# A change to a kernel

A Trainium2 kernel in raw Bass for eight cores. Each change is traced through the code before it is run; then its result is given, and at the end why.

## The inputs

From the reference program:

~~~python
kernel_name = 'mk_sandwich_d1_jaxref_1024_83c07e'
def setup_inputs(seed: int = 0):
    np.random.seed(seed)
    _w = jnp.asarray
    def _L0_attn_setup():
        import jax, jax.numpy as jnp
        import numpy as np
        D_MODEL = 1024
        NUM_HEADS = 16
        WINDOW = 128
        DISP = WINDOW // 2
        SHIFTED = True
        NEG = -9000000000000000.0
        def _create_mask(w):
            m = np.ones((w, w), dtype=np.float32)
            m[:DISP, -DISP:] = 0.0
            m[-DISP:, :DISP] = 0.0
            return jnp.asarray(m)
        key = jax.random.key(seed)
        ks = jax.random.split(key, 5)
        b, s, d = (4, 8192, D_MODEL)
        sc = 1.0 / np.sqrt(d)
        return {'x': jax.random.normal(ks[0], (b, s, d), jnp.float32), 'w_qkv': jax.random.normal(ks[1], (d, 3 * d), jnp.float32) * sc, 'b_qkv': jax.random.normal(ks[2], (3 * d,), jnp.float32) * 0.02, 'w_o': jax.random.normal(ks[3], (d, d), jnp.float32) * sc, 'b_o': jax.random.normal(ks[4], (d,), jnp.float32) * 0.02}
    _L0_attn_in = _L0_attn_setup()
    def _L0_ffn_setup():
        import jax, jax.numpy as jnp
        import numpy as np
        B, S, D = (2, 2048, 1024)
        I = 512
        E = 16
        TOP_K = 2
        def _mlp(x, wg, wu, wd):
            return jnp.einsum('bsi,id->bsd', jax.nn.silu(x @ wg) * (x @ wu), wd)
        key = jax.random.key(seed)
        ks = jax.random.split(key, 10)
        sc_d = 1.0 / np.sqrt(D)
        sc_i = 1.0 / np.sqrt(I)
        return {'x': jax.random.normal(ks[0], (B, S, D), dtype=jnp.float32), 'gate_w': jax.random.normal(ks[1], (D, E), dtype=jnp.float32) * sc_d, 'gate_b': jnp.zeros((E,), dtype=jnp.float32), 'shared_wg': jax.random.normal(ks[2], (D, I), dtype=jnp.float32) * sc_d, 'shared_wu': jax.random.normal(ks[3], (D, I), dtype=jnp.float32) * sc_d, 'shared_wd': jax.random.normal(ks[4], (I, D), dtype=jnp.float32) * sc_i, 'experts_wg': jax.random.normal(ks[5], (E, D, I), dtype=jnp.float32) * sc_d, 'experts_wu': jax.random.normal(ks[6], (E, D, I), dtype=jnp.float32) * sc_d, 'experts_wd': jax.random.normal(ks[7], (E, I, D), dtype=jnp.float32) * sc_i}
    _L0_ffn_in = _L0_ffn_setup()
    _d = {
        "L0_attn_x": _L0_attn_in["x"],
        "L0_attn_w_qkv": _L0_attn_in["w_qkv"],
        "L0_attn_b_qkv": _L0_attn_in["b_qkv"],
        "L0_attn_w_o": _L0_attn_in["w_o"],
        "L0_attn_b_o": _L0_attn_in["b_o"],
        "L0_ffn_gate_w": _L0_ffn_in["gate_w"],
        "L0_ffn_gate_b": _L0_ffn_in["gate_b"],
        "L0_ffn_shared_wg": _L0_ffn_in["shared_wg"],
        "L0_ffn_shared_wu": _L0_ffn_in["shared_wu"],
        "L0_ffn_shared_wd": _L0_ffn_in["shared_wd"],
        "L0_ffn_experts_wg": _L0_ffn_in["experts_wg"],
        "L0_ffn_experts_wu": _L0_ffn_in["experts_wu"],
        "L0_ffn_experts_wd": _L0_ffn_in["experts_wd"],
    }
    _x0 = _d["L0_attn_x"]
    _d["L0_attn_x"] = jax.random.normal(jax.random.fold_in(jax.random.key(seed), 1), (8, 4096, 1024), dtype=_x0.dtype)
    del _x0
    return _d
~~~

## The kernel

This version passes the check below. Parts that the changes do not touch are left out, as marked.

~~~python
from contextlib import ExitStack
import numpy as np
import concourse.bass as bass
import concourse.mybir as mybir
F32 = mybir.dt.float32
HALF = mybir.dt.float16
I32 = mybir.dt.int32
U8 = mybir.dt.uint8
NPHALF = np.float16
AF = mybir.ActivationFunctionType
ALU = mybir.AluOpType
AX = mybir.AxisListType
D = 1024
NE = 16
DI = 512
NQ = 2
ST = 128 * NQ
NSEG = 2 * NQ
NSLOT = 4
NCH = 24
NX = 7
GB = 4
C_REV, C_THR, C_LOW = 0, 16, 48
NCF = 304
NJ = 80
NOH = 6
OB = 4
WBLOCKS = (0, 2, 1, 3, 4, 5)
NWST = 4
SH_SLOT = (NE + 1) % NSLOT
NYB = 5
NXB = 6
NOB = 3
def build(ntok):
    nc = bass.Bass("TRN2", target_bir_lowering=False)
    NT = ntok // 128
    NG = NT // NQ
    NTILE = 2 * NT + NE - 1
    NSTEP = NTILE - NSLOT + 1
    NPT = NT - 2 * NQ
    NSB = 16
    EARLY = [0, 2, 0, 4, 0, 6] + [4 * (gi % 2) for gi in range(6, NSB)]
    NSH = NT
    xh = nc.dram_tensor("x", [ntok, D], F32, kind="ExternalInput")
    wqkv = nc.dram_tensor("wqkv", [6, 128, 8, 512], F32, kind="ExternalInput")
    wo = nc.dram_tensor("wo", [128, 8, D], F32, kind="ExternalInput")
    gatew = nc.dram_tensor("gatew", [D, NE], F32, kind="ExternalInput")
    swg = nc.dram_tensor("swg", [128, 8 * DI], F32, kind="ExternalInput")
    swu = nc.dram_tensor("swu", [128, 8 * DI], F32, kind="ExternalInput")
    swd = nc.dram_tensor("swd", [128, 4 * D], F32, kind="ExternalInput")
    ewg = nc.dram_tensor("ewg", [NE, 128, 8 * DI], F32, kind="ExternalInput")
    ewu = nc.dram_tensor("ewu", [NE, 128, 8 * DI], F32, kind="ExternalInput")
    ewd = nc.dram_tensor("ewd", [NE, 128, 4 * D], F32, kind="ExternalInput")
    bqk = nc.dram_tensor("bqk", [128, 16], F32, kind="ExternalInput")
    bvcol = nc.dram_tensor("bvcol", [128, 8], F32, kind="ExternalInput")
    borow = nc.dram_tensor("borow", [1, D], F32, kind="ExternalInput")
    gbrow = nc.dram_tensor("gbrow", [1, NE], F32, kind="ExternalInput")
    consth = nc.dram_tensor("consth", [128, 512 + ntok // 128], HALF, kind="ExternalInput")
    constf = nc.dram_tensor("constf", [128, NCF], F32, kind="ExternalInput")
    outh = nc.dram_tensor("out", [ntok, D], F32, kind="ExternalOutput")
    x2h = nc.dram_tensor("x2h", [ntok, D], F32)
    z2h = nc.dram_tensor("z2h", [ntok, D], HALF)
    yh = nc.dram_tensor("yh", [NTILE * 128, D], F32)
    scr = nc.dram_tensor("scr", [NE + 1, 128, NCH * 512], HALF)
# ... lines 65 to 68 left out
    def sb(name, shape, dt, stack=ctx):
        return stack.enter_context(nc.sbuf_tensor(name, shape, dt))
    def sem(name):
        return ctx.enter_context(nc.semaphore(name))
# ... lines 73 to 126 left out
    rr = sb("rr", [128, 8], F32, ctx_a)
    glr = sb("glr", [128, 2, GB * NQ, NE], F32, ctx_a)
    gl = sb("gl", [128, GB * NQ, NE], F32, ctx_a)
    ge = sb("ge", [128, GB * NQ, NE], F32, ctx_a)
    m1 = sb("m1", [128, GB * NQ], F32, ctx_a)
    m2 = sb("m2", [128, GB * NQ], F32, ctx_a)
    mi = sb("mi", [128, GB * NQ], F32, ctx_a)
    den = sb("den", [128, GB * NQ], F32, ctx_a)
    cnt = sb("cnt", [128, NT, NE], HALF, ctx_a)
    cum = sb("cum", [128, NT + 1, NE], HALF, ctx_a)
# ... lines 137 to 186 left out
    psa = ctx.enter_context(nc.psum_tensor("PSA", [128, 8, 512], F32))
    PS = psa.ap()
    PSH = psa.ap().bitcast(HALF)
# ... lines 190 to 242 left out
    s_t2 = sem("s_t2")
    s_gl = sem("s_gl")
    s_z2 = sem("s_z2")
    s_yfm = sem("s_yfm")
# ... lines 247 to 256 left out
    s_ptev = sem("s_ptev")
    s_x2 = sem("s_x2")
    s_glb = sem("s_glb")
    s_cnt = sem("s_cnt")
# ... lines 261 to 274 left out
    def kpf(s):
        return s.rearrange("(k p) f -> p k f", p=128)
    def flat(t):
        return t.rearrange("p a b -> p (a b)")
    def rows(dram, t, n):
        return dram[128 * t:128 * (t + n), :].rearrange("(q p) d -> p q d", p=128)
    def n_of(j, ring):
        return j // ring + 1
    def prog_gpsimd(gp):
# ... lines 284 to 293 left out
        def convert(e, lo, src):
            return gp.dma_start(out=scr[e][:, lo:lo + 4096].rearrange("p (a f) -> p a f", f=2048),
                                in_=src.rearrange("p (a f) -> p a f", f=2048))
# ... lines 297 to 299 left out
        for e in range(NE):
            s_conv = s_conv0 if e < NSLOT else s_conv1
            if e == NE - 2:
                gp.wait_ge(s_shw, 16)
            elif e == NE - 1:
                gp.wait_ge(s_w0[0], 16)
            elif e >= 1:
                gp.wait_ge(s_x2, NQ * e)
            convert(e, 0, ewg[e]).then_inc(s_conv, 16)
            convert(e, 4096, ewu[e]).then_inc(s_conv, 16)
# ... lines 310 to 321 left out
        def fetch(t):
            gp.indirect_dma_start(
                out=y1b[:, t % NYB, :], out_offset=None, in_=yh[:, :],
                in_offset=bass.IndirectOffsetOnAxis(ap=posi[:, 0, t:t + 1], axis=0)).then_inc(s_y1[t % NYB], 16)
            gp.indirect_dma_start(
                out=y2b[:, t % NYB, :], out_offset=None, in_=yh[:, :],
                in_offset=bass.IndirectOffsetOnAxis(ap=posi[:, 1, t:t + 1], axis=0)).then_inc(s_y2[t % NYB], 16)
# ... lines 329 to 338 left out
    def prog_sync(sp):
        def load_x(t):
            sp.dma_start(out=xr[:, t % NX, :], in_=xh[128 * t:128 * (t + 1), :]
                         ).then_inc(s_x[t % NX], 16)
        def load_w(b):
            if b >= NWST:
                sp.wait_ge(s_wcd, b - NWST + 1)
                sp.wait_ge(s_wca, b - NWST + 1)
            sp.dma_start(out=wst[:, b % NWST, :, :], in_=wqkv[WBLOCKS[b]]
                         ).then_inc(s_wst[b % NWST], 16)
# ... lines 349 to 365 left out
        def z1_transpose(t):
            g, q = t // NQ, t % NQ
            sp.wait_ge(s_z1, t + 1)
            if g >= 2:
                sp.wait_ge(s_v, 4 * (g - 1))
            else:
                sp.wait_ge(s_wcd, 6)
                sp.wait_ge(s_wca, 6)
            sp.dma_start_transpose(out=z1_fm[g % 2][:, :, 128 * q:128 * q + 128],
                                   in_=z1_tm[:, q, :]).then_inc(s_z1d[q], 16)
        for t in range(NQ, 3 * NQ):
            z1_transpose(t)
        for t in range(NT):
# ... lines 379 to 383 left out
            if t == NT - NQ:
                sp.wait_ge(s_conv0, 16 * 3 * NSLOT)
                sp.dma_start(out=wslot[:, 1, :].bitcast(HALF), in_=scr[0]).then_inc(s_w0[0], 16)
            sp.wait_ge(s_x2, t + 1)
            sp.dma_start(out=x2h[128 * t:128 * (t + 1), :], in_=xr[:, t % NX, :]
                         ).then_inc(s_x2st[t % 4], 16)
# ... lines 390 to 396 left out
            if t + NX < NT:
                sp.wait_ge(s_x2st[t % 4], 16 * n_of(t, 4))
                load_x(t + NX)
            if t % NQ == NQ - 1 and t + 3 * NQ < NT:
                for q in range(NQ):
                    z1_transpose(t + 2 * NQ + 1 + q)
# ... lines 403 to 442 left out
        def load_x2(t):
            sp.dma_start(out=x2b[:, t % NXB, :], in_=x2h[128 * t:128 * (t + 1), :]
                         ).then_inc(s_x2l[t % NXB], 16)
# ... lines 446 to 455 left out
    def prog_tensor(pe):
        def mm8(out, lhs, rhs):
            last = None
            for kc in range(8):
                last = pe.matmul(out, lhs(kc), rhs(kc), start=(kc == 0), stop=(kc == 7))
            return last
        def z1_tr(t):
            pe.wait_ge(s_z1, t + 1)
            if t == 0:
                pe.wait_ge(s_cst, 32)
            else:
                pe.wait_ge(s_z1fm, t)
            for c in range(8):
                last = pe.transpose(PSH[:, 4, 128 * c:128 * c + 128],
                                    z1_tm[:, t % 2, 128 * c:128 * c + 128], ids)
            last.then_inc(s_tr1, 1)
        def qk(g, c):
            if c == 0 and g == 0:
                pe.wait_ge(s_z1fm, NQ)
            elif c == 0:
                for q in range(NQ):
                    pe.wait_ge(s_z1d[q], 16 * g)
            if c >= 2:
                pe.wait_ge(s_qkev, 16 * g + 2 * c - 2)
            elif g >= 1:
                pe.wait_ge(s_vev, 4 * (g - 1) + 3 + c)
            for which in range(2):
                off = 1024 * which + 128 * c
                last = mm8(PS[:, c % 2, ST * which:ST * which + ST],
                           lambda kc: wqkv_sb[:, kc, off:off + 128], lambda kc: z1_fm[g % 2][:, kc, :])
            last.then_inc(s_qk, 1)
        def v_half(g, vi):
            half, q = vi // 2, vi % 2
            if vi < 2:
                pe.wait_ge(s_qkev, 16 * g + 14 + 2 * vi)
            else:
                pe.wait_ge(s_vev, 4 * g + vi - 1)
            mm8(PS[:, vi % 2, :], lambda kc: z1_fm[g % 2][:, kc, 128 * q:128 * q + 128],
                lambda kc: wqkv_sb[:, kc, 2048 + 512 * half:2048 + 512 * half + 512]
                ).then_inc(s_v, 1)
        def scores(g, p):
            pe.wait_ge(s_qkev, 16 * g + 4 * p + 4)
            if 4 * g + p >= 2:
                pe.wait_ge(s_sub, 4 * g + p - 1)
            b = 2 + p % 2
            for ci in range(2):
                c = 2 * p + ci
                for s in range(NSEG):
                    o = ST * ci + 64 * s
                    pe.matmul(PS[0:64, b, o:o + 64],
                              qf[0:64, c, 64 * s:64 * s + 64], kf[0:64, c, 64 * s:64 * s + 64],
                              start=True, stop=True, tile_position=(0, 0))
                    last = pe.matmul(PS[64:128, b, o:o + 64],
                                     qf[64:128, c, 64 * s:64 * s + 64],
                                     kf[64:128, c, 64 * s:64 * s + 64],
                                     start=True, stop=True, tile_position=(64, 64))
            last.then_inc(s_s, 1)
        def p_tr(g, p):
            pe.wait_ge(s_p, 4 * g + p + 1)
            if g == NG - 1 and p == 3:
                pe.wait_ge(s_yfm, 1)
            elif 4 * g + p >= 1:
                pe.wait_ge(s_ptev, 4 * g + p)
            else:
                pe.wait_ge(s_z1fm, NQ)
            for blk in range(4):
                last = pe.transpose(PSH[:, 4, 128 * blk:128 * blk + 128],
                                    psb[:, p % 2, 128 * blk:128 * blk + 128], ids)
            last.then_inc(s_pt, 1)
        def pv(g, p, parity):
            if parity == 0:
                pe.wait_ge(s_ptev, 4 * g + p + 1)
                if p == 0:
                    pe.wait_ge(s_vev, 4 * (g + 1))
                if 4 * g + p >= 1:
                    pe.wait_ge(s_of, 4 * g + p)
            else:
                pe.wait_ge(s_pva, 4 * g + p + 1)
            for ci in range(2):
                c = 2 * p + ci
                for s in range(parity, NSEG, 2):
                    tq = s // 2
                    for hp in range(2):
                        last = pe.matmul(
                            PS[64 * hp:64 * hp + 64, 5, ST * ci + 64 * s:ST * ci + 64 * s + 64],
                            vt[64 * parity:64 * parity + 64, tq,
                               128 * c + 64 * hp:128 * c + 64 * hp + 64],
                            pts[64 * parity:64 * parity + 64, p % 2,
                                ST * ci + 128 * tq + 64 * hp:ST * ci + 128 * tq + 64 * hp + 64],
                            start=True, stop=True, tile_position=(64 * parity, 64 * hp))
            last.then_inc(s_pva if parity == 0 else s_pv, 1)
        def out_proj(t, jh):
            g, q = t // NQ, t % NQ
            bank = 6 if t + 1 < NT else 2
            if jh == 0:
                pe.wait_ge(s_of, 4 * (g + 1))
                if t == 0:
                    pe.wait_ge(s_bob, 1)
                elif t + 1 < NT:
                    pe.wait_ge(s_x2, t)
                else:
                    pe.wait_ge(s_sh, 2)
                if q == 0 and g >= 1:
                    pe.wait_ge(s_gl, g)
            pe.matmul(PS[:, bank + jh, :], esel[:, :], bobs[:, 512 * jh:512 * jh + 512],
                      start=True, stop=False)
            for c in range(8):
                last = pe.matmul(PS[:, bank + jh, :], of[:, c, 128 * q:128 * q + 128],
                                 wo_sb[:, c, 512 * jh:512 * jh + 512], start=False,
                                 stop=(c == 7))
            if jh == 1:
                last.then_inc(s_wo, 1)
        def z2_tr(t):
            pe.wait_ge(s_z2, t + 1)
            g, q = t // NQ, t % NQ
            bank = 4 if t + NQ < NT else 7
            if g + 1 < NG:
                pe.wait_ge(s_ptev, 4 * (g + 1) + 3 + q)
            elif q == 0:
                pe.wait_ge(s_x2, t + 1)
            else:
                pe.wait_ge(s_yfm, t - NPT)
            for c in range(8):
                last = pe.transpose(PSH[:, bank, 128 * c:128 * c + 128],
                                    z2_tm[:, t % 2, 128 * c:128 * c + 128], ids)
            last.then_inc(s_tr2, 1)
        def gate(g):
            if NQ * g < NPT:
                for q in range(NQ):
                    pe.wait_ge(s_z2d[q], 16 * (g + 1))
            else:
                pe.wait_ge(s_yfm, NQ * (g + 1) - NPT)
            pe.wait_ge(s_x2, NQ * (g + 1))
            if g == 0:
                pe.wait_ge(s_gw, 16)
            for q in range(NQ):
                t = NQ * g + q
                last = mm8(PS[:, 6, NE * q:NE * q + NE],
                           lambda kc: z2_fm[:, t // 4, kc, 128 * (t % 4):128 * (t % 4) + 128],
                           lambda kc: gatew_sb[:, kc, :])
            last.then_inc(s_gate, 1)
        z1_tr(0)
        z1_tr(1)
        def have_w(n):
            pe.wait_ge(s_wcd, n)
            pe.wait_ge(s_wca, n)
        have_w(2)
        for c in range(4):
            qk(0, c)
        have_w(4)
        for c in range(4, 8):
            qk(0, c)
        have_w(5)
        v_half(0, 0)
        v_half(0, 1)
        have_w(6)
        v_half(0, 2)
        v_half(0, 3)
        def shared_up(gi, slot, bank, halves=(0, 1)):
            sg, i = gi // 4, gi % 4
            for which in halves:
                base = 8192 * which + 256 * i
                last = mm8(PS[:, bank + which, :],
                           lambda k: wslot[:, slot, base + 1024 * k:base + 1024 * k + 256].bitcast(HALF),
                           lambda k: z2_fm[:, sg, k, :])
            if 1 in halves:
                last.then_inc(s_su, 1)
        def shared_early(gi, halves=(0, 1)):
            if gi == 0:
                pe.wait_ge(s_vev, 4 * NG)
                pe.wait_ge(s_shw, 16)
            elif EARLY[gi] in EARLY[:gi]:
                pe.wait_ge(s_sh, gi - EARLY[gi - 1::-1].index(EARLY[gi]))
            elif EARLY[gi] == 2:
                pe.wait_ge(s_sub, 4 * NG)
            elif EARLY[gi] == 4:
                pe.wait_ge(s_of, 4 * NG)
                pe.wait_ge(s_yfm, NT - NQ - NPT)
            else:
                pe.wait_ge(s_gl, NG)
                pe.wait_ge(s_yfm, NT - NPT)
            shared_up(gi, 0, EARLY[gi], halves)
        for i in range(NG + 1):
            now, nxt, prv = i < NG, i + 1 < NG, i >= 1
            a = NQ * (i - 1)
            if not now:
                break
            if now:
                scores(i, 0)
                scores(i, 1)
            if prv:
                out_proj(a, 0)
                out_proj(a, 1)
            if now:
                p_tr(i, 0)
            if nxt:
                qk(i + 1, 0)
                qk(i + 1, 1)
            if now:
                scores(i, 2)
                pv(i, 0, 0)
            if nxt:
                qk(i + 1, 2)
            if now:
                pv(i, 0, 1)
            if prv:
                out_proj(a + 1, 0)
            if now:
                p_tr(i, 1)
            if prv:
                out_proj(a + 1, 1)
            if i + 1 == NG:
                shared_early(0)
            if now:
                scores(i, 3)
                pv(i, 1, 0)
            if nxt:
                qk(i + 1, 3)
            if now:
                pv(i, 1, 1)
            if nxt:
                qk(i + 1, 4)
            if now:
                p_tr(i, 2)
            if i + 1 == NG:
                shared_early(1)
            if nxt:
                qk(i + 1, 5)
            if now:
                pv(i, 2, 0)
            if i + 1 == NG:
                z2_tr(a)
            if nxt:
                qk(i + 1, 6)
            if now:
                pv(i, 2, 1)
                p_tr(i, 3)
            if nxt:
                qk(i + 1, 7)
            if now:
                pv(i, 3, 0)
            if nxt:
                v_half(i + 1, 0)
            if now:
                pv(i, 3, 1)
            if i + 1 == NG:
                z2_tr(a + 1)
            if nxt:
                v_half(i + 1, 1)
                v_half(i + 1, 2)
                v_half(i + 1, 3)
            if prv:
                gate(i - 1)
            if i == 0:
                pe.wait_ge(s_bvm, 1)
                pe.wait_ge(s_wo_ld, 16)
                for jh in range(2):
                    last = mm8(PS[:, 6 + jh, :], lambda c: bvm[:, c, :],
                               lambda c: wo_sb[:, c, 512 * jh:512 * jh + 512])
                last.then_inc(s_bmm, 1)
        out_proj(NT - 2, 0)
        out_proj(NT - 2, 1)
        out_proj(NT - 1, 0)
        out_proj(NT - 1, 1)
        shared_early(2)
        shared_early(3)
        z2_tr(NT - 2)
        shared_early(4, (0,))
        z2_tr(NT - 1)
        shared_early(4, (1,))
        gate(NG - 1)
        shared_early(5)
        pe.wait_ge(s_cnt, NG // GB + 1)
        pe.matmul(PS[:, 2, :], ustr, flat(cnt[:, :, :]), start=True, stop=False)
        pe.matmul(PS[:, 2, :], ones, flat(cum[:, 0:NT, :]), start=False, stop=True)
        pe.matmul(PS[:, 3, 0:NE], ones, cum[:, NT, :], start=True, stop=True).then_inc(s_rank, 1)
        def token_of_row(n):
            pe.wait_ge(s_oh, n + 1)
            for q in range(OB):
                t = (OB * n + q) % NT
                lhs = oh_row[:, n % NOH, q, :]
                last = pe.matmul(PS[:, 6, 0:NJ], lhs, oh_val[:, n % NOH, q, :],
                                 start=(OB * n + q == 0), stop=(OB * n + q == 2 * NT - 1))
                if t >= 16:
                    last = pe.matmul(PS[:, 7, 0:NJ], lhs, oh_til[:, n % NOH, q, :],
                                     start=(OB * n + q == 16), stop=(OB * n + q == 2 * NT - 1))
            last.then_inc(s_ix, 1)
        for gi in range(6, NSB):
            shared_early(gi)
            if 9 <= gi <= 13:
                for n in range(3 * (gi - 9), 3 * (gi - 8)):
                    token_of_row(n)
            if gi == 13:
                token_of_row(15)
        r_slot = pe.alloc_register("r_slot")
        pe.wait_ge(s_tbl, 1)
        def z_tr(j):
            pe.wait_ge(s_zg[j % 4], 16 * n_of(j, 4))
            if j >= 1:
                pe.wait_ge(s_zfm, j)
            else:
                pe.wait_ge(s_sh, NSB)
            for c in range(8):
                last = pe.transpose(PSH[:, 0, 128 * c:128 * c + 128],
                                    zt[:, j % 4, 128 * c:128 * c + 128], ids)
            last.then_inc(s_zt, 1)
        def weights_of(j):
            pe.reg_load(r_slot, t_slot[0:1, j:j + 1])
            return pe.snap(r_slot, min_val=0, max_val=NSLOT - 1)
        def chunk(v_slot, i):
            ch = wslot[:, bass.ds(v_slot, 1), 1024 * i:1024 * (i + 1)]
            return ch.rearrange("p a f -> p (a f)").bitcast(HALF)
        def address_of(mm):
            return bass.RegisterHandle(mm.ins.ins[0].regref, pe.engine)
        def up_first(j, v_slot):
            pe.wait_ge(s_zfm, j + 1)
            if j < NSLOT:
                for s in range(j + 1):
                    pe.wait_ge(s_w0[s], 16)
            else:
                pe.wait_ge(s_wg[(j - NSLOT) % NSLOT], 16 * n_of(j - NSLOT, NSLOT))
            if j >= 2:
                pe.wait_ge(s_h, j - 1)
            first = None
            for k in range(4):
                for which in range(2):
                    mm = pe.matmul(PS[:, 2 + 2 * (j % 2) + which, :],
                                   zfm[:, j % 2, 128 * k:128 * k + 128],
                                   chunk(v_slot, 8 * which + k), start=(k == 0), stop=False)
                    first = first or address_of(mm)
                    pe.free_register(address_of(mm))
            return first
        def up_second(j, v_slot):
            for k in range(4, 8):
                for which in range(2):
                    mm = pe.matmul(PS[:, 2 + 2 * (j % 2) + which, :],
                                   zfm[:, j % 2, 128 * k:128 * k + 128],
                                   chunk(v_slot, 8 * which + k), start=False, stop=(k == 7))
                    pe.free_register(address_of(mm))
            mm.then_inc(s_up, 1)
        def h_tr(j):
            pe.wait_ge(s_h, j + 1)
            if j >= 1:
                pe.wait_ge(s_hfm, j)
            for i in range(4):
                last = pe.transpose(PSH[:, 1, 128 * i:128 * i + 128],
                                    hb[:, j % 2, 128 * i:128 * i + 128], ids)
            last.then_inc(s_ht, 1)
        def down(j, v_slot):
# ... lines 805 to 809 left out
            if j >= 1:
                pe.wait_ge(s_yd, j)
                pe.wait_ge(s_ya, j)
            else:
                pe.wait_ge(s_idx, 1)
            for half in range(2):
                for i in range(4):
# ... lines 817 to 819 left out
                    pe.free_register(address_of(mm))
                mm.then_inc(s_dn0 if half == 0 else s_dn, 1)
        def forget(v_slot, first):
            n = int(first.name.split("_")[-1])
            pe.free_register(bass.RegisterHandle(f"PE_tmp_{n - 2}", pe.engine))
            pe.free_register(v_slot.val)
# ... lines 826 to 867 left out
    def prog_scalar(act):
        def norm(stage, t, rs, nm, src, dst):
            k = 2 * stage + t % 2
            act.wait_ge(s_var[stage], t + 1)
            act.activation(out=rs, in_=mva[:, k, 1:2], func=AF.Ln, bias=epsc[:, 0:1], scale=1.0)
            act.drain()
            act.activation(out=rs, in_=rs, func=AF.Exp, scale=-0.5)
            act.drain()
            act.activation(out=nm, in_=ngm[:, k:k + 1], func=AF.Identity, bias=0.0, scale=rs)
            act.drain()
            return act.activation(out=dst, in_=src, func=AF.Identity, bias=nm, scale=rs)
        def ln1(t):
            if t >= 2 * NQ:
                act.wait_ge(s_z1d[t % 2], 16 * (t // 2 - 1))
            elif t >= NQ:
                act.wait_ge(s_tr1, t - 1)
            norm(0, t, rsa[:, t % 2:t % 2 + 1], nma[:, t % 2:t % 2 + 1],
                 xr[:, t % NX, :], z1_tm[:, t % 2, :]).then_inc(s_z1, 1)
        def ln2(t):
            bank = 6 if t + 1 < NT else 2
            ps = PS[:, bank:bank + 2, :].rearrange("p a b -> p (a b)")
            norm(1, t, rsa[:, 2 + t % 2:3 + t % 2], nma[:, 2 + t % 2:3 + t % 2], ps, ps
                 ).then_inc(s_t2, 1)
        def ln3(t):
            if t >= 2:
                act.wait_ge(s_z2st[t % 2], 16 * (t // 2))
                if t - 2 < NPT:
                    act.wait_ge(s_z2d[t % 2], 16 * (t // 2))
                else:
                    act.wait_ge(s_tr2, t - 1 - NPT)
            norm(2, t, rstd3[:, t:t + 1], nmr3[:, t:t + 1], xr[:, t % NX, :], z2_tm[:, t % 2, :]
                 ).then_inc(s_z2, 1)
        def copy(out, src):
            return act.activation(out=out, in_=src, func=AF.Identity, bias=0.0, scale=1.0)
        def z1_evac(t):
            act.wait_ge(s_tr1, t + 1)
            copy(z1_fm0[:, :, 128 * (t % 2):128 * (t % 2) + 128],
                 PSH[:, 4, :].rearrange("p (a c) -> p a c", c=128)).then_inc(s_z1fm, 1)
        def z2_evac(t):
            act.wait_ge(s_tr2, t + 1 - NPT)
            copy(z2_fm[:, t // 4, :, 128 * (t % 4):128 * (t % 4) + 128],
                 PSH[:, 4 if t + NQ < NT else 7, :].rearrange("p (a c) -> p a c", c=128)).then_inc(s_yfm, 1)
        def qk_evac(g, c):
            act.wait_ge(s_qk, 8 * g + c + 1)
            if g >= 1:
                act.wait_ge(s_s, 4 * (g - 1) + c // 2 + 1)
            act.activation(out=qf[:, c, :], in_=PS[:, c % 2, 0:ST], func=AF.Identity,
                           bias=bqk8[:, c:c + 1], scale=0.125).then_inc(s_qkev, 1)
            act.activation(out=kf[:, c, :], in_=PS[:, c % 2, ST:2 * ST], func=AF.Identity,
                           bias=bqk_sb[:, 8 + c:9 + c], scale=1.0).then_inc(s_qkev, 1)
        def v_evac(g, vi):
            act.wait_ge(s_v, 4 * g + vi + 1)
            if g >= 1:
                act.wait_ge(s_pv, 4 * g)
            copy(vt[:, vi % 2, 512 * (vi // 2):512 * (vi // 2) + 512], PS[:, vi % 2, :]
                 ).then_inc(s_vev, 1)
        def exps(g, p):
            act.wait_ge(s_sub, 4 * g + p + 1)
            if 4 * g + p >= 2:
                act.wait_ge(s_pt, 4 * g + p - 1)
            act.activation(out=psb[:, p % 2, :], in_=sm[:, p % 2, :],
                           func=AF.Exp).then_inc(s_exp, 1)
        def o_evac(g, p):
            act.wait_ge(s_pv, 4 * g + p + 1)
            if g >= 1:
                act.wait_ge(s_wo, NQ * g)
            copy(of[:, 2 * p:2 * p + 2, :], PS[:, 5, :].rearrange("p (a c) -> p a c", c=ST)
                 ).then_inc(s_of, 1)
        def logits(g):
            n = g // GB
            q0 = NQ * (g % GB)
            act.wait_ge(s_gate, g + 1)
            if n >= 2:
                act.wait_ge(s_glb, n - 1)
            copy(glr[:, n % 2, q0:q0 + NQ, :],
                 PS[:, 6, 0:NQ * NE].rearrange("p (q e) -> p q e", e=NE)).then_inc(s_gl, 1)
        def gate_exp(n, q0=0, q1=GB * NQ):
            act.wait_ge(s_glb, n + 1)
            act.activation(out=ge[:, q0:q1, :], in_=gl[:, q0:q1, :], func=AF.Exp,
                           scale=-1.0).then_inc(s_ge, 1)
        def shared_silu(gi, bank):
            act.wait_ge(s_su, gi + 1)
            if gi >= NSB:
                act.wait_ge(s_sd, 4 * ((gi - NSB) // 4 + 1))
            act.activation(out=hss[:, gi // 4 % 4, gi % 4, :], in_=PS[:, bank, :],
                           func=AF.Silu).then_inc(s_sgs, 1)
        def cast_w(b):
            o = 512 * WBLOCKS[b]
            act.wait_ge(s_wst[b % NWST], 16 * n_of(b, NWST))
            copy(wqkv_sb[:, 4:8, o:o + 512], wst[:, b % NWST, 4:8, :]).then_inc(s_wca, 1)
        act.wait_ge(s_eps, 1)
        ln1(0)
        ln1(1)
        z1_evac(0)
        z1_evac(1)
        cast_w(0)
        cast_w(1)
        act.wait_ge(s_bq8, 1)
        qk_evac(0, 0)
        qk_evac(0, 1)
        cast_w(2)
        qk_evac(0, 2)
        qk_evac(0, 3)
        cast_w(3)
        for c in range(4, 8):
            qk_evac(0, c)
        cast_w(4)
        ln1(2)
        v_evac(0, 0)
        cast_w(5)
        v_evac(0, 1)
        ln1(3)
        v_evac(0, 2)
        v_evac(0, 3)
        for i in range(NG):
            now, nxt, prv = i < NG, i + 1 < NG, i >= 1
            a = NQ * (i - 1)
            if now:
                exps(i, 0)
            if prv:
                ln2(a)
            if nxt:
                qk_evac(i + 1, 0)
            if now:
                exps(i, 1)
            if nxt:
                qk_evac(i + 1, 1)
                qk_evac(i + 1, 2)
            if now:
                o_evac(i, 0)
                exps(i, 2)
            if prv:
                ln3(a)
            if nxt:
                qk_evac(i + 1, 3)
            if now:
                o_evac(i, 1)
            if prv:
                ln2(a + 1)
            if nxt:
                qk_evac(i + 1, 4)
            if now:
                exps(i, 3)
            if nxt:
                qk_evac(i + 1, 5)
            if i + 1 == NG:
                shared_silu(0, EARLY[0])
            if i + 1 == NG:
                z2_evac(a)
            if nxt:
                qk_evac(i + 1, 6)
            if now:
                o_evac(i, 2)
            if prv:
                ln3(a + 1)
            if nxt:
                qk_evac(i + 1, 7)
                v_evac(i + 1, 0)
            if now:
                o_evac(i, 3)
            if i + 1 == NG:
                shared_silu(1, EARLY[1])
            if i + 1 == NG:
                z2_evac(a + 1)
            if i + 2 < NG:
                ln1(a + 6)
            if nxt:
                v_evac(i + 1, 1)
                v_evac(i + 1, 2)
            if i + 2 < NG:
                ln1(a + 7)
            if nxt:
                v_evac(i + 1, 3)
            if prv:
                logits(i - 1)
            if i > GB and i % GB == 1:
                gate_exp(i // GB - 1)
        n = NG // GB - 1
        gate_exp(n, 0, (GB - 1) * NQ)
        ln2(NT - 2)
        ln2(NT - 1)
        shared_silu(2, EARLY[2])
        ln3(NT - 2)
        z2_evac(NT - 2)
        ln3(NT - 1)
        z2_evac(NT - 1)
        logits(NG - 1)
        gate_exp(n + 1, (GB - 1) * NQ, GB * NQ)
        for gi in range(3, 8):
            shared_silu(gi, EARLY[gi])
        def row_values(n):
            t, r = OB * n % NT, n % NOH
            act.wait_ge(s_oht, n + 1)
            if n >= NOH:
                act.wait_ge(s_ix, n - NOH + 1)
            for q in range(OB):
                last = act.activation(out=oh_val[:, r, q, :], in_=oh_til[:, r, q, :],
                                      func=AF.Identity, bias=0.0, scale=valf[:, t + q:t + q + 1])
            last.then_inc(s_oh, 1)
        for n in range(2 * NT // OB):
            if n % 3 == 0 and n < 15:
                shared_silu(8 + n // 3, EARLY[8 + n // 3])
            row_values(n)
        for gi in range(13, NSB):
            shared_silu(gi, EARLY[gi])
        def silu(j):
            act.wait_ge(s_up, j + 1)
            if j >= 2:
                act.wait_ge(s_h, j - 1)
            act.activation(out=gs[:, j % 2, :], in_=PS[:, 2 + 2 * (j % 2), :],
                           func=AF.Silu).then_inc(s_gs, 1)
        silu(0)
        for j in range(NTILE):
            if j + 1 < NTILE:
                silu(j + 1)
            act.wait_ge(s_dn, j + 1)
            if j >= 3:
                act.wait_ge(s_yst[j % 3], 16 * n_of(j - 3, 3))
            act.activation(out=ysb[:, j % 3, 512:1024], in_=PS[:, 7, :], func=AF.Identity,
                           bias=0.0, scale=1.0).then_inc(s_ya, 1)
            act.wait_ge(s_yd, j + 1)
            act.wait_ge(s_ya, j + 1)
            act.dma_start(out=yh[128 * j:128 * (j + 1), :], in_=ysb[:, j % 3, :]
                          ).then_inc(s_yst[j % 3], 16)
        def norm3(t):
            act.wait_ge(s_x2l[t % NXB], 16 * n_of(t, NXB))
            if t == 0:
                act.wait_ge(s_dn, NTILE)
            if t >= NOB:
                act.wait_ge(s_o, t - NOB + 1)
            act.activation(out=acc[:, t % NOB, :], in_=x2b[:, t % NXB, :], func=AF.Identity,
                           bias=nmr3[:, t:t + 1], scale=rstd3[:, t:t + 1]).then_inc(s_z2f, 1)
        def norm4(t):
            rs = rstd4[:, t % 2:t % 2 + 1]
            nm = nmr4[:, t % 2:t % 2 + 1]
            act.wait_ge(s_var[3], t + 1)
            act.activation(out=rs, in_=mv[:, t % 2, 1:2], func=AF.Ln, bias=epsc[:, 0:1], scale=1.0)
            act.drain()
            act.activation(out=rs, in_=rs, func=AF.Exp, scale=-0.5)
            act.drain()
            act.activation(out=nm, in_=nm4[:, t % 2:t % 2 + 1], func=AF.Identity, bias=0.0, scale=rs)
            act.drain()
            if t >= NOB:
                act.wait_ge(s_ost[t % NOB], 16 * n_of(t - NOB, NOB))
            act.activation(out=ob[:, t % NOB, :], in_=acc[:, t % NOB, :], func=AF.Identity,
                           bias=nm, scale=rs).then_inc(s_o, 1)
        norm3(0)
        for t in range(NT):
            if t + 1 < NT:
                norm3(t + 1)
            norm4(t)
            if t % 2 == 0 and 4 <= t < 20:
                shared_silu(NSB + t - 4, 0)
                shared_silu(NSB + t - 3, 2)
    def prog_vector(v):
        def stats(dst, src):
            v.drain()
            v.bn_stats(bnst[:, 0, :], src[:, 0:512])
            v.bn_stats(bnst[:, 1, :], src[:, 512:1024])
            v.drain()
            return v.bn_aggr(dst, flat(bnst.ap()))
        def norm_stats(stage, t, src):
            k = 2 * stage + t % 2
            stats(mva[:, k, :], src)
            v.drain()
            v.tensor_scalar(out=ngm[:, k:k + 1], in0=mva[:, k, 0:1], scalar1=-1.0, scalar2=None,
                            op0=ALU.mult, op1=ALU.bypass).then_inc(s_var[stage], 1)
        def stats1(t):
            if t >= 2:
                v.wait_ge(s_z1, t - 1)
            v.wait_ge(s_x[t % NX], 16 * n_of(t, NX))
            norm_stats(0, t, xr[:, t % NX, :])
        def attn_of(t):
            bank = 6 if t + 1 < NT else 2
            return PS[:, bank:bank + 2, :].rearrange("p a b -> p (a b)")
        def stats2(t):
            v.wait_ge(s_wo, t + 1)
            norm_stats(1, t, attn_of(t))
        def x2_add(t):
            v.wait_ge(s_t2, t + 1)
            x = xr[:, t % NX, :]
            v.tensor_tensor(out=x, in0=attn_of(t), in1=x, op=ALU.add).then_inc(s_x2, 1)
        def stats3(t):
            if t >= 2:
                v.wait_ge(s_z2, t - 1)
            norm_stats(2, t, xr[:, t % NX, :])
        def sub_max(g, p):
            sc = PS[:, 2 + p % 2, :].rearrange("p (s t) -> p s t", t=64)
            v.wait_ge(s_s, 4 * g + p + 1)
            v.tensor_reduce(mx[:, p % 2, :], sc, axis=AX.X, op=ALU.max)
            v.drain()
            if 4 * g + p >= 2:
                v.wait_ge(s_exp, 4 * g + p - 1)
            v.tensor_tensor(out=sm[:, p % 2, :].rearrange("p (s t) -> p s t", t=64), in0=sc,
                            in1=mx[:, p % 2, :].unsqueeze(2).broadcast_to([128, 8, 64]),
                            op=ALU.subtract).then_inc(s_sub, 1)
# ... lines 1164 to 1173 left out
        def pt_evac(g, p):
            v.wait_ge(s_pt, 4 * g + p + 1)
            if 4 * g + p >= 2:
                v.wait_ge(s_pv, 4 * g + p - 1)
            v.tensor_copy(pts[:, p % 2, :], PSH[:, 4, 0:512]).then_inc(s_ptev, 1)
        nt = GB * NQ
        PARTS = [(n, n, 0, nt) for n in range(NG // GB - 1)]
        PARTS += [(NG // GB - 1, NG // GB - 1, 0, nt - NQ), (NG // GB, NG // GB - 1, nt - NQ, nt)]
        def over_q(col):
            return col.unsqueeze(2).broadcast_to([128, col.shape[1], NE])
# ... lines 1184 to 1196 left out
        def gating_bias(part):
            k, n, q0, q1 = PARTS[part]
            v.wait_ge(s_gl, GB * n + q1 // NQ)
            v.drain()
            v.tensor_tensor(out=gl[:, q0:q1, :], in0=glr[:, n % 2, q0:q1, :],
                            in1=gbb[:, :].unsqueeze(1).broadcast_to([128, q1 - q0, NE]),
                            op=ALU.add).then_inc(s_glb, 1)
        def gating_first(part):
            k, n, q0, q1 = PARTS[part]
            o1 = oh1[:, nt * n + q0:nt * n + q1, :]
            l, e = gl[:, q0:q1, :], ge[:, q0:q1, :]
            v.wait_ge(s_ge, k + 1)
            v.tensor_scalar(out=e, in0=e, scalar1=1.0, scalar2=None, op0=ALU.add, op1=ALU.bypass)
            v.drain()
            v.reciprocal(l, e)
            v.drain()
            first_best(o1, m1, q0, q1)
            v.scalar_tensor_tensor(out=l, in0=o1, scalar=-2.0, in1=l, op0=ALU.mult, op1=ALU.add)
            v.drain()
        def gating_second(part):
            k, n, q0, q1 = PARTS[part]
            t0, t1 = nt * n + q0, nt * n + q1
            o1 = oh1[:, t0:t1, :]
            o2 = oh2[:, t0:t1, :]
            d = den[:, q0:q1]
            first_best(o2, m2, q0, q1)
            v.tensor_tensor(out=d, in0=m1[:, q0:q1], in1=m2[:, q0:q1], op=ALU.add)
            v.drain()
            v.reciprocal(d, d)
            v.drain()
            v.tensor_tensor(out=gw1[:, t0:t1], in0=m1[:, q0:q1], in1=d, op=ALU.mult)
            v.tensor_tensor(out=gw2[:, t0:t1], in0=m2[:, q0:q1], in1=d, op=ALU.mult)
            v.tensor_tensor(out=cnt[:, t0:t1, :], in0=o1, in1=o2, op=ALU.add)
            v.drain()
        def gating_count(part):
            k, n, q0, q1 = PARTS[part]
            for t in range(nt * n + q0, nt * n + q1):
                last = v.tensor_tensor(out=cum[:, t + 1, :], in0=cum[:, t, :], in1=cnt[:, t, :],
                                       op=ALU.add)
                v.drain()
            last.then_inc(s_cnt, 1)
        def shared_gate_up(gi, bank):
            h = hss[:, gi // 4 % 4, gi % 4, :]
            v.wait_ge(s_sgs, gi + 1)
            v.tensor_tensor(out=h, in0=h, in1=PS[:, bank, :], op=ALU.mult).then_inc(s_sh, 1)
        def shared_early(gi):
            shared_gate_up(gi, EARLY[gi] + 1)
        def cast_w(b):
            o = 512 * WBLOCKS[b]
            v.wait_ge(s_wst[b % NWST], 16 * n_of(b, NWST))
            v.tensor_copy(wqkv_sb[:, 0:4, o:o + 512], wst[:, b % NWST, 0:4, :]).then_inc(s_wcd, 1)
        stats1(0)
        stats1(1)
        cast_w(0)
        cast_w(1)
        v.wait_ge(s_cst, 32)
        v.tensor_scalar(out=bqk8[:, :], in0=bqk_sb[:, 0:8], scalar1=0.125, scalar2=None,
                        op0=ALU.mult, op1=ALU.bypass).then_inc(s_bq8, 1)
        v.memset(cum[:, 0, :], 0.0)
        cast_w(2)
        cast_w(3)
        stats1(2)
        stats1(3)
        cast_w(4)
        cast_w(5)
        v.wait_ge(s_bias, 80)
        v.tensor_copy(bvm[:, :, :], bvc[:, :].unsqueeze(2).broadcast_to([128, 8, 128])
                      ).then_inc(s_bvm, 1)
        for i in range(NG):
            now, prv = i < NG, i >= 1
            a = NQ * (i - 1)
            if now:
                sub_max(i, 0)
                normalise(i, 0)
            if prv:
                stats2(a)
            if now:
                pt_evac(i, 0)
                sub_max(i, 1)
            if prv:
                x2_add(a)
            if now:
                normalise(i, 1)
                sub_max(i, 2)
                pt_evac(i, 1)
            if prv:
                stats3(a)
            if now:
                normalise(i, 2)
            if prv:
                stats2(a + 1)
            if now:
                pt_evac(i, 2)
                sub_max(i, 3)
            if prv:
                x2_add(a + 1)
            if now:
                normalise(i, 3)
            if i + 1 == NG:
                shared_early(0)
            if prv:
                stats3(a + 1)
            if now:
                pt_evac(i, 3)
            if i + 2 < NG:
                stats1(a + 6)
                stats1(a + 7)
            if i == 0:
                v.wait_ge(s_bmm, 1)
                for r in (0, 32):
                    v.tensor_tensor(out=bobf[r:r + 1, :], in0=bobf[r:r + 1, :],
                                    in1=PS[r:r + 1, 6:8, :].rearrange("p a b -> p (a b)"),
                                    op=ALU.add)
                v.drain()
                v.wait_ge(s_sel, 1)
                v.tensor_copy(bobs[0:1, :], bobf[0:1, :])
                v.tensor_copy(bobs[32:33, :], bobf[32:33, :])
                v.drain()
                v.tensor_tensor(out=bobs[32:33, :], in0=bobf[32:33, :], in1=bobs[32:33, :],
                                op=ALU.subtract).then_inc(s_bob, 1)
            n = (i - 1) // GB - 1
            if n >= 0:
                if i % GB == 1:
                    gating_bias(n)
                elif i % GB == 2:
                    gating_first(n)
                elif i % GB == 3:
                    gating_second(n)
                else:
                    gating_count(n)
        p0, p1 = NG // GB - 1, NG // GB
        shared_early(1)
        gating_bias(p0)
        gating_first(p0)
        stats2(NT - 2)
        stats2(NT - 1)
        x2_add(NT - 2)
        stats3(NT - 2)
        x2_add(NT - 1)
        stats3(NT - 1)
        shared_early(2)
        gating_second(p0)
        gating_count(p0 - 1)
        gating_count(p0)
        gating_bias(p1)
        gating_first(p1)
        gating_second(p1)
        gating_count(p1)
        shared_early(3)
        shared_early(4)
        v.wait_ge(s_rank, 1)
        thr = cf[:, C_THR:C_THR + 32].unsqueeze(1).broadcast_to([128, NE, 32])
        low = cf[:, C_LOW:C_LOW + NE * NE].rearrange("p (a b) -> p a b", b=NE)
        jj = iota[:, 0:NJ].unsqueeze(2).broadcast_to([128, NJ, NE])
        b32 = big[:, 0:NE * 32].rearrange("p (a b) -> p a b", b=32)
        b16 = big[:, 0:NE * NE].rearrange("p (a b) -> p a b", b=NE)
        bj = big[:, :].rearrange("p (a b) -> p a b", b=NE)
        bt = big[:, 0:NT * NE].rearrange("p (a b) -> p a b", b=NE)
        v.tensor_tensor(out=b32, in0=PS[:, 3, 0:NE].unsqueeze(2).broadcast_to([128, NE, 32]),
                        in1=thr, op=ALU.is_gt)
        v.drain()
        v.tensor_reduce(ntl[:, :], b32, axis=AX.X, op=ALU.add)
        v.drain()
        v.tensor_tensor(out=b16, in0=ntl[:, :].unsqueeze(1).broadcast_to([128, NE, NE]), in1=low,
                        op=ALU.mult)
        v.drain()
        v.tensor_reduce(stt_e[:, :], b16, axis=AX.X, op=ALU.add)
        v.drain()
        v.tensor_tensor(out=end_e[:, :], in0=stt_e[:, :], in1=ntl[:, :], op=ALU.add)
        v.tensor_scalar(out=stt_e[:, :], in0=stt_e[:, :], scalar1=128.0, scalar2=None,
                        op0=ALU.mult, op1=ALU.bypass)
        v.drain()
        v.tensor_tensor(out=pos[:, :, :], in0=PS[:, 2, :].rearrange("p (t e) -> p t e", e=NE),
                        in1=stt_e[:, :].unsqueeze(1).broadcast_to([128, NT, NE]), op=ALU.add)
        v.drain()
        shared_early(5)
        for k, oh in enumerate((oh1, oh2)):
            v.tensor_tensor(out=bt, in0=oh[:, :, :], in1=pos[:, :, :], op=ALU.mult)
            v.drain()
            v.tensor_reduce(posf[:, k, :], bt, axis=AX.X, op=ALU.add)
            v.drain()
        v.tensor_copy(posi[:, :, :], posf[:, :, :])
        v.drain()
        v.tensor_scalar(out=til_i[:, :, :], in0=posi[:, :, :], scalar1=7, scalar2=None,
                        op0=ALU.arith_shift_right, op1=ALU.bypass)
        v.tensor_scalar(out=row_i[:, :, :], in0=posi[:, :, :], scalar1=127, scalar2=None,
                        op0=ALU.bitwise_and, op1=ALU.bypass)
        v.drain()
        v.tensor_copy(til_f[:, :, :], til_i[:, :, :])
        v.tensor_copy(row_f[:, :, :], row_i[:, :, :])
        v.drain()
        shared_early(6)
        shared_early(7)
        def one_hot(n):
            k, t, r = OB * n // NT, OB * n % NT, n % NOH
            if n >= NOH:
                v.wait_ge(s_ix, n - NOH + 1)
            v.tensor_tensor(out=oh_til[:, r, :, :],
                            in0=iota[:, 0:NJ].unsqueeze(1).broadcast_to([128, OB, NJ]),
                            in1=til_f[:, k, t:t + OB].unsqueeze(2).broadcast_to([128, OB, NJ]),
                            op=ALU.is_equal)
            v.tensor_tensor(out=oh_row[:, r, :, :],
                            in0=iota.unsqueeze(1).broadcast_to([128, OB, 128]),
                            in1=row_f[:, k, t:t + OB].unsqueeze(2).broadcast_to([128, OB, 128]),
                            op=ALU.is_equal).then_inc(s_oht, 1)
        v.tensor_copy(valf[:, :], val)
        for r in range(2):
            v.wait_ge(s_z2st[r], 16 * (NT // 2))
        for n in range(2 * NT // OB):
# ... lines 1406 to 1422 left out
        v.tensor_scalar(out=ej[:, :], in0=ej[:, :], scalar1=float(NE - 1), scalar2=None,
                        op0=ALU.min, op1=ALU.bypass)
        v.drain()
        v.tensor_scalar(out=ej_i[:, :], in0=ej[:, :], scalar1=1.0, scalar2=None,
# ... lines 1427 to 1434 left out
        v.tensor_scalar(out=t_src[:, :], in0=ej[:, :], scalar1=float(NSLOT),
                        scalar2=float(NE), op0=ALU.add, op1=ALU.min)
        v.drain()
        v.tensor_tensor(out=t_flag[:, 0:NJ - 1], in0=chg[:, 0:NJ - 1], in1=ixf[:, 0:NJ - 1],
                        op=ALU.mult).then_inc(s_tbl, 1)
        shared_early(15)
        def z_evac(j):
            v.wait_ge(s_zt, j + 1)
            if j >= 2:
                v.wait_ge(s_up, j - 1)
            v.tensor_copy(zfm[:, j % 2, :], PSH[:, 0, 0:D]).then_inc(s_zfm, 1)
        def gate_up(j):
            v.wait_ge(s_gs, j + 1)
            if j >= 2:
                v.wait_ge(s_ht, j - 1)
            v.tensor_tensor(out=hb[:, j % 2, :], in0=gs[:, j % 2, :],
                            in1=PS[:, 3 + 2 * (j % 2), :], op=ALU.mult).then_inc(s_h, 1)
        def h_evac(j):
            v.wait_ge(s_ht, j + 1)
            if j >= 2:
                v.wait_ge(s_dn, j - 1)
            v.tensor_copy(hfm[:, j % 2, :], PSH[:, 1, 0:DI]).then_inc(s_hfm, 1)
        def y_evac(j):
            v.wait_ge(s_dn0, j + 1)
            if j >= 3:
                v.wait_ge(s_yst[j % 3], 16 * n_of(j - 3, 3))
            v.tensor_copy(ysb[:, j % 3, 0:512], PS[:, 6, :]).then_inc(s_yd, 1)
# ... lines 1462 to 1471 left out
        for t in range(NT):
# ... lines 1473 to 1489 left out
            v.tensor_scalar(out=nm4[:, t % 2:t % 2 + 1], in0=mv[:, t % 2, 0:1], scalar1=-1.0,
                            scalar2=None, op0=ALU.mult, op1=ALU.bypass).then_inc(s_var[3], 1)
            if t % 2 == 1 and 5 <= t < 21:
                shared_gate_up(NSB + t - 5, 1)
                shared_gate_up(NSB + t - 4, 3)
# ... lines 1495 to 1503 left out
def _permute_wqkv(w_qkv):
    w = np.asarray(w_qkv, np.float32)
    idx = np.zeros(3 * D, np.int64)
    for c in range(8):
        for j in range(128):
            h = 2 * c + (1 if j >= 64 else 0)
            m = j % 64
            idx[128 * c + j] = h * 192 + m
# ... lines 1512 to 1516 left out
def _rows(w):
    w = np.asarray(w, np.float32)
    a, f = w.shape[-2:]
    w = w.reshape(w.shape[:-2] + (a // 128, 128, f))
    return np.ascontiguousarray(np.swapaxes(w, -3, -2))
def _host_layout(b_qkv, b_o, gate_b):
    bqk = np.zeros((128, 16), np.float32)
    b_qkv = np.asarray(b_qkv, np.float32)
    for c in range(8):
        for p in range(128):
            h = 2 * c + (1 if p >= 64 else 0)
            m = p % 64
            bqk[p, c] = b_qkv[h * 192 + m]
# ... lines 1530 to 1572 left out
~~~

## The check

Each version is built for the chip and then run in the instruction-level simulator with its race detector on. The run must end, and the outputs must be finite and agree with the reference within bounds. A version can fail by a data race, a semaphore race, a deadlock, NaN or inf, wrong values, a read of memory that it has not written, or a refusal by the build. The simulator fills memory that was never written with NaN and refuses most reads of bytes that still belong to an earlier tile. The race detector takes semaphore waits and drains, with what follows from them, as order. Queue order serves between TensorE's matmuls and transposes, except in the row-tile case below; on another engine it does not order a compute instruction's write after an earlier compute instruction's read, whatever the distance. It also counts as data races, when nothing orders them, two engines on one PSUM bank and 32-partition quadrant, reads included; two matmuls from different row tiles of one tiling mode into one bank and quadrant; and two Pool instructions in which different Q7 cores both read or both write the same 16 partitions, the cores being counted from each operand's start partition. A wait on an engine's compute instruction covers its earlier compute instructions. Most reads of SBUF or PSUM bytes last written under another tensor's name are refused, padding included.

## Change 1, to the kernel above

~~~diff
--- before.py
+++ after.py
@@ -555,8 +555,8 @@
                     pe.wait_ge(s_x2, t)
                 else:
                     pe.wait_ge(s_sh, 2)
-                if q == 0 and g >= 1:
-                    pe.wait_ge(s_gl, g)
+                if q == 0 and g >= 2:
+                    pe.wait_ge(s_gl, g - 1 if g + 1 < NG else g)
             pe.matmul(PS[:, bank + jh, :], esel[:, :], bobs[:, 512 * jh:512 * jh + 512],
                       start=True, stop=False)
             for c in range(8):
@@ -585,9 +585,11 @@
                     pe.wait_ge(s_z2d[q], 16 * (g + 1))
             else:
                 pe.wait_ge(s_yfm, NQ * (g + 1) - NPT)
-            pe.wait_ge(s_x2, NQ * (g + 1))
+            pe.wait_ge(s_x2, min(NQ * (g + 2), NT))
             if g == 0:
                 pe.wait_ge(s_gw, 16)
+            else:
+                pe.wait_ge(s_gl, g)
             for q in range(NQ):
                 t = NQ * g + q
                 last = mm8(PS[:, 6, NE * q:NE * q + NE],
@@ -702,9 +704,12 @@
                 z2_tr(a + 1)
             if nxt:
                 v_half(i + 1, 1)
+            if i >= 2:
+                gate(i - 2)
+            if nxt:
                 v_half(i + 1, 2)
                 v_half(i + 1, 3)
-            if prv:
+            if i + 1 == NG:
                 gate(i - 1)
             if i == 0:
                 pe.wait_ge(s_bvm, 1)
@@ -1033,14 +1038,17 @@
                 ln1(a + 6)
             if nxt:
                 v_evac(i + 1, 1)
+            if i >= 2:
+                logits(i - 2)
+            if nxt:
                 v_evac(i + 1, 2)
             if i + 2 < NG:
                 ln1(a + 7)
             if nxt:
                 v_evac(i + 1, 3)
-            if prv:
+            if i + 1 == NG:
                 logits(i - 1)
-            if i > GB and i % GB == 1:
+            if i > GB and i % GB == 2:
                 gate_exp(i // GB - 1)
         n = NG // GB - 1
         gate_exp(n, 0, (GB - 1) * NQ)
@@ -1314,15 +1322,14 @@
                 v.drain()
                 v.tensor_tensor(out=bobs[32:33, :], in0=bobf[32:33, :], in1=bobs[32:33, :],
                                 op=ALU.subtract).then_inc(s_bob, 1)
-            n = (i - 1) // GB - 1
+            n = (i - 2) // GB - 1
             if n >= 0:
-                if i % GB == 1:
+                if i % GB == 2:
                     gating_bias(n)
-                elif i % GB == 2:
                     gating_first(n)
                 elif i % GB == 3:
                     gating_second(n)
-                else:
+                elif i % GB == 0:
                     gating_count(n)
         p0, p1 = NG // GB - 1, NG // GB
         shared_early(1)
~~~

### Trace

**Step 1, the hunks.**
1. `out_proj`: the `s_gl` wait at q == 0 becomes `g - 1` for 2 <= g < NG-1 and `g` for g = NG-1. It guards PSUM bank 6.
2. `gate`: the `s_x2` wait rises from `NQ*(g+1)` to `min(NQ*(g+2), NT)`, and a new wait `s_gl >= g` applies for g >= 1. Bank 6, columns 0:32.
3. PE loop: `gate(i-2)` goes between `v_half(i+1,1)` and `v_half(i+1,2)`, and `gate(i-1)` remains only for i = NG-1.
4. ACT loop: `logits(i-2)` goes after `v_evac(i+1,1)`, `logits(i-1)` remains only on the last trip, and `gate_exp` moves to `i % GB == 2`. It touches `glr`, `ge`, `s_gl` and `s_ge`.
5. DVE loop: n = (i-2)//GB - 1, with bias and first both at remainder 2, second at 3 and count at 0.

**Step 2, sizes.** x is 8 x 4096 rows over eight cores, so ntok = 4096, NT = 32, NG = 16, NPT = 28. `PS[:, 2, :]`, viewed as (t e) with e = 16, agrees with NT = 32.

**Step 3, hunk 1.** Question: can `out_proj` overwrite logits in bank 6 that are still unread? On trip i the group is g = i-1.
- i = 2, g = 1: no gate has been issued yet, so no wait is needed.
- i = 3, g = 2: gate(0) was issued on trip 2, and the wait is `s_gl >= 1`.
- i = 8, g = 7: the last gate issued is gate(5), its logits bring `s_gl` to 6, and the wait is 6.
- i = 15, g = 14: the last gate is gate(12), and the wait is 13.
- After the loop, g = 15: gate(14) is the last, and the wait is 15.

Each wait equals the number of gates issued so far. `pe.wait_ge(s_gl, g - 1 if g + 1 < NG else g)` covers the reads.

**Step 4, hunk 2 on ordinary trips.** Question: can `gate(i-2)` write bank 6 while ACT or DVE still uses the attention result there? On trip i the `out_proj` tokens are a = 2(i-1) and a+1 = 2i-1. With g = i-2 the wait is `s_x2 >= 2i`, which means that x2_add(2i-1) has finished.
- i = 2: gate(0) waits for 4, and tokens 0..3 have been projected by then.
- i = 8: gate(6) waits for 16, and tokens up to 15 have been projected.
- i = 15: gate(13) waits for min(30, 32) = 30, and tokens up to 29 have been projected.

x2_add follows ln2 through `s_t2`, so the ACT work on the bank is done as well. For gate after gate, `s_gl >= g` requires logits(g-1). All of these can be met.

**Step 5, hunk 3 on the last trip.** At i = 15, `if i + 1 == NG: gate(i - 1)` calls gate(14). Its wait is `pe.wait_ge(s_x2, min(NQ * (g + 2), NT))`, that is min(2 * 16, 32) = 32. Question: can `s_x2` reach 32 at that point of the PE queue?

The increment is in `x2_add(t)`, one per token, so 32 requires x2_add(30) and x2_add(31). In the vector program both are after the loop: `stats2(NT - 2)`, `stats2(NT - 1)`, `x2_add(NT - 2)`, then `x2_add(NT - 1)`. stats2(30) starts with `v.wait_ge(s_wo, t + 1)`, that is `s_wo >= 31`. The increment of `s_wo` is on `out_proj(t, 1)`.

On PE, projections inside the loop reach tokens a and a+1 with a = 28 on trip 15, so `s_wo` is 30. `out_proj(NT - 2, 0)` and the calls after it stand after the loop, behind gate(14) on the same queue. PE therefore waits for x2_add(31), while x2_add(31) needs a projection that PE has not reached.

**Step 6, looking for an escape.** Question: might another increment raise `s_x2`? The printed text increments it only in `x2_add`. The other users (`prog_gpsimd`'s `NQ * e`, `prog_sync`'s and `z2_tr`'s `t + 1`, `out_proj`'s `t`) wait on it with per-token counts, and `out_proj(31)` itself expects `s_x2` to be tokens done. Trip i = NG is not executed, and `if not now: break` issues nothing before it. Parts of `prog_sync` and `prog_gpsimd` are left out, but an extra increment there would contradict those counts. The old wait for gate(14) was NQ * 15 = 30, which the loop reaches. The cycle stays.

**Step 7, hunk 4.** Question: does an earlier trip block ACT? ACT reaches logits(i-2) after v_evac(i+1,1), matching PE's order of v_half(i+1,1) then gate(i-2). With i = 10, logits(8) has n = 2 and waits `s_glb >= 1`, given by gating_bias(0) on DVE trip 6. That is satisfied in time. On trip 15 logits(13) runs, and logits(14) then waits for `s_gate >= 15`, which gate(14) never gives. ACT thus stops too.

**Step 8, hunk 5.** At i = 6, n = 0: gating_bias(0) waits `s_gl >= 4`, and logits(3) on trip 5 supplies it. gating_first(0) follows at once and waits `s_ge >= 1`, from gate_exp(0) at the end of ACT trip 6. Question: does ACT need later DVE work to get there? logits(4) needs gate(4) with `s_x2 >= 12`, and x2_add(11) is already in DVE trip 6. ln1(16) and ln1(17) need stats1, also issued before the gating code. No cycle.

gating_second(0) comes at i = 7 and gating_count(0) at i = 8. At i = 9 nothing is called. Part 1 uses 10, 11, 12; part 2 uses 14, 15, and its count is the one after the loop, `gating_count(p0 - 1)`. Each part is counted once.

After the loop, gating_bias(3) waits `s_gl >= 12 + 6//2 = 15`. This needs logits(14), hence gate(14), so DVE halts even before stats2(30). The cycle has a second arm: PE waits for x2_add(31), which stands behind a DVE wait on gate(14)'s own result.

**Step 9, weighing.** Bank 6 sharing, the `glr` ring and the gating schedule hold for trips 0 to 14. The one fault is gate(14)'s wait for `s_x2 >= 32`, issued ahead of the projections of tokens 30 and 31. It follows from queue order alone, is the same on every schedule, and no data fault was found before it. The forecast is that the run stops near the end of the attention phase with PE, ACT and DVE all waiting.

Verdict before the run: it deadlocks (chance of passing: 2 in 100).

### Result

The version deadlocked.

~~~text
DeadlockException: Deadlock detected!
simulate(): machine quiescent with 5 timeline(s) still parked — deadlock:
  Core 0: PE waits for DVE, DVE waits for ACT, ACT waits for PE.
  Core 0: PE is stuck at I-11853 (EventSemaphore, just before kernel.py:460): s_x2 (Sem212) is 30 and must be >= 32. DVE I-26057 (TensorTensor, kernel.py:1157) would add 1, but comes 37 instructions after I-26020, where DVE is stuck; 1 more instruction would add to it.
  Core 0: DVE is stuck at I-26020 (EventSemaphore, just before kernel.py:1209): s_gl (Sem198) is 14 and must be >= 15. ACT I-22763 (Activation, kernel.py:906) would add 1, but comes 2 instructions after I-22761, where ACT is stuck; 1 more instruction would add to it.
  Core 0: ACT is stuck at I-22761 (EventSemaphore, just before kernel.py:906): s_gate (Sem177) is 14 and must be >= 15. PE I-11870 (Matmult, kernel.py:460) would add 1, but comes 17 instructions after I-11853, where PE is stuck; 1 more instruction would add to it.
  Core 0: SP is stuck at I-365 (EventSemaphore, just before kernel.py:388): s_x2 (Sem212) is 30 and must be >= 31. DVE I-26057 (TensorTensor, kernel.py:1157) would add 1, but comes 37 instructions after I-26020, where DVE is stuck; 1 more instruction would add to it.
  Core 0: PL is stuck at I-4820 (EventSemaphore, just after kernel.py:295): s_z2st0 (Sem125) is 240 and must be >= 256. SP I-368 (DMACopy, kernel.py:391) would add 16, but comes 3 instructions after I-365, where SP is stuck.
~~~

## Trying a fix

Step 5 already found this fault. PE at I-11853 is gate(14), where `s_x2` is 30 and must be >= 32; DVE waits for `s_gl` >= 15 and ACT for `s_gate` >= 15, the second arm that step 8 gives. SP and PL only follow. The repair must ask gate(14) for 30.

~~~diff
--- before.py
+++ after.py
@@ -586,5 +586,5 @@
             else:
                 pe.wait_ge(s_yfm, NQ * (g + 1) - NPT)
-            pe.wait_ge(s_x2, min(NQ * (g + 2), NT))
+            pe.wait_ge(s_x2, NQ * (g + 2) if g + 2 < NG else NQ * (g + 1))
             if g == 0:
                 pe.wait_ge(s_gw, 16)
~~~

Gates 0 to 13 keep 2(g+2), gate(14) asks for 30 and gate(15) for 32: each time the tokens projected so far, so bank 6 stays guarded and x2_add(29) releases gate(14). Its `s_gl` >= 14 comes from logits(13), ahead of logits(14) on ACT. Then logits(14) frees gating_bias(3) and the projections of tokens 30 and 31. The risk is a fault after the loop that the deadlock hid; the part counts and `s_cnt` of 5 agree. Chance of passing: 93 in 100.

The patched version passed the check.

The run confirms that gate(14) can be issued with `s_x2` at 30, and that no second fault lay behind the deadlock in this check; the patched version was not run on a chip. The patch cures the fault and gives up nothing of the change: the gates up to gate(13) keep their delay and their wait. The hunks ran only together, so none is proven alone.

## Why change 1 failed

The rule comes from the code: a wait stops its queue, so an increment that depends on later instructions of that queue never comes. Before the change `NQ * (g + 1)` protected every gate, since each one counted only tokens whose projections stood ahead of it on PE. A chip would hang too: the Trainium skill's page on debugging hangs names unsatisfiable semaphore waits as a cause of kernel hangs.

The trace in hindsight. The forecast was right. Step 5 decided it, and steps 7 and 8 found the arm that the message prints, with DVE held ahead of stats2(30). Step 6 inferred that the left-out parts of `prog_sync` and `prog_gpsimd` add nothing to `s_x2`; the message bears this out, with DVE's TensorTensor as the pending increment. One support in step 6 is false: `out_proj(31)` does not wait on `s_x2`, since at t = NT-1 its branch is `pe.wait_ge(s_sh, 2)`; `out_proj(30)` is the last projection that waits on `s_x2`. The conclusion of the step does not need it. The patched version settles the doubts of steps 3, 4 and 8 for this check, since it keeps the moved gates and the gating schedule.

To carry over. When a consumer is delayed by one loop trip and its wait threshold is raised to match, evaluate the threshold at the drained last trip, where the consumer is not delayed, and check that no increment needed to reach the threshold depends on an instruction behind that wait in its own queue.
